# Gated routed expert and two shared MLPs with a reaction-diffusion step

A Trainium2 kernel in raw Bass, and a series of changes to it. Each change is traced through the code, then its result is given.

The kernel runs 55 passes of eight 128-wide hidden chunks on the tensor engine: two fp32 passes over the first token of each sample, 21 expert units of gathered samples, and 32 shared passes over 16 tiles. Weights arrive raw in fp32 and are cut into a high half by the scalar engine and a low half by a subtraction, counted on `w_hi` and `w_lo`; the hidden values of the expert and shared passes are split in the same way. The second product accumulates in four PSUM banks, which the scalar and vector engines evacuate into `EO` from pass 2 on. The sync engine loads samples and tiles and stores unit results to a scratch tensor, while GpSimd loads the unit weights. Semaphores order the engines against one another, and buffers made after the `early` stack closes reuse the space of the unit weights.

## The inputs

The reference program's inputs, by name, type and shape:

~~~text
x: float32 [128, 64, 256]
itok_B_0_2: int32 [128]
condB_zX: float32 [128]
condB_zY: float32 [128]
condB_zR: float32 [128]
L0_cond_wi: float32 [5, 256, 1024]
L0_cond_wo: float32 [5, 1024, 256]
L0_cond_swi: float32 [2, 256, 1024]
L0_cond_swo: float32 [2, 1024, 256]
L0_cond_g1: float32 [768, 256]
L0_cond_g2: float32 [256, 3]
~~~

## The kernel

This version passes the check below. Parts that the changes do not touch are left out, as marked.

~~~python
from contextlib import ExitStack
import concourse.bass as bass
from concourse import mybir
F32 = mybir.dt.float32
F32R = mybir.dt.float32r
I32 = mybir.dt.int32
ALU = mybir.AluOpType
ACT = mybir.ActivationFunctionType
AX_X = mybir.AxisListType.X
NS, S, D, F, E = 128, 64, 256, 1024, 5
NC = F // 128
NBIG, NSMALL = 14, 7
NU = NBIG + NSMALL
NSLOT = 8 * NBIG + 4 * NSMALL
NT = NS // 8
HRING = 3
NH = 4
LAG = 2
ROWS_AT = 3
LAST_ORDER = (0, 3, 1, 2)
PRE, EXP, SH = "pre", "exp", "sh"
PASSES = ([(PRE, i) for i in range(2)] + [(EXP, u) for u in range(NU)] +
          [(SH, 2 * t + b) for t in range(NT) for b in range(2)])
FIRST = 2 + NU
NP = len(PASSES)
CHUNKS = [(n, c) for n in range(NP) for c in range(NC)]
G = len(CHUNKS)
def width(n):
    kind, i = PASSES[n]
    return 128 if kind == PRE else 512 if kind == SH or i < NBIG else 256
def blocks(n):
    return width(n) // 128
def tile_of(n):
    kind, i = PASSES[n]
    return 0 if kind == PRE else 1 + i if kind == EXP else 1 + NU + i // 2
def block_order(n):
    return LAST_ORDER if n == NP - 1 else range(blocks(n))
ACC = {}
# ... lines 39 to 41 left out
def acc_before(n, j):
    return max([ACC[m, j] for m in range(n) if (m, j) in ACC], default=0)
def tile_parts(n, c):
    if n == 0 or n >= FIRST - 1:
        return []
    tile = tile_of(n) + 1
    big = tile <= NBIG
    if c == 4:
        return [(tile, 0 if big else None)]
    return [(tile, 1)] if c == 5 and big else []
T_ORDER = ["counts"]
# ... lines 53 to 66 left out
T_AT = {key: i + 1 for i, key in enumerate(T_ORDER)}
XT_ORDER = [key for key in T_ORDER if isinstance(key, tuple)]
XT_AT = {key: i + 1 for i, key in enumerate(XT_ORDER)}
def next_tile(n, c):
    if c != 4 or n < FIRST - 1 or n >= NP - 2:
        return None
    if n == FIRST - 1:
        return 0
    t, b = PASSES[n][1] // 2, PASSES[n][1] % 2
    return t + 1 if b == 1 else None
LAST_PASS = {tile_of(n): n for n in range(NP)}
def tile_last(tile):
    return (tile, 1) if (tile, 1) in T_AT else (tile, None)
FIRST_CUTS = {(0, 2): (0, 0), (0, 4): (0, 2), (0, 5): (0, 1), (0, 6): (0, 3), (0, 7): (1, 0), (1, 1): (1, 1), (1, 5): (2, 0),
              (1, 6): (2, 2), (2, 1): (2, 1), (2, 2): (2, 3), (2, 4): (1, 3), (2, 7): (1, 2)}
def cuts_at(n, c):
    out = [FIRST_CUTS[n, c]] if (n, c) in FIRST_CUTS else []
    if 2 <= n < 1 + NU and c in (2, 3, 5, 6):
        out.append((n + 1, {2: 0, 3: 2, 5: 1, 6: 3}[c]))
    return out
CUT_ORDER = [k for n, c in CHUNKS for k in cuts_at(n, c)]
CUT_HI = {k: i + 1 for i, k in enumerate(CUT_ORDER)}
CUT_LO = CUT_HI
def slots_of(u):
    return (8 * u, 8) if u < NBIG else (8 * NBIG + 4 * (u - NBIG), 4)
class Tally:
    def __init__(self, sem):
        self.sem = sem
        self.n = 0
    def up(self, k=1):
        self.n += k
        return self.sem, k
def cond_resid_program(nc, x, itok, zx, zy, zr, wi, wo, swi, swo, g1, g2, out):
    eo_d = nc.dram_tensor("eo_scratch", (NS + NSLOT, S, D), F32, kind="Internal").ap()
    ctx = ExitStack()
    with ctx:
        def sb(name, shape, dt=F32, c=ctx):
            return c.enter_context(nc.sbuf_tensor(name, shape, dt))
        def sem(name):
            return ctx.enter_context(nc.semaphore(name))
        SWH = [sb(f"swh{i}", [128, 2, F], F32R) for i in range(2)]
        SWL = [sb(f"swl{i}", [128, 2, F], F32R) for i in range(2)]
        SWO = [sb(f"swo{i}", [128, NC, 2 * D], F32R) for i in range(2)]
        HH = sb("hh", [128, NH, 512], F32R)
        HL = sb("hl", [128, NH, 512], F32R)
        XH = [sb(f"xh{i}", [128, 1024], F32R) for i in range(2)]
        XL = [sb(f"xl{i}", [128, 1024], F32R) for i in range(2)]
        XF = sb("xf", [128, 2, 128])
        HF = sb("hf", [128, NH, 128])
        XS = [sb(f"xs{i}", [128, 4, D]) for i in range(2)]
        EO = [sb(f"eo{i}", [128, 4, D]) for i in range(2)]
# ... lines 118 to 142 left out
        WB = sb("wb", [128, 6, NT])
        NZ = sb("nz", [128, NT])
        C2 = sb("c2", [128, NT])
        with ExitStack() as early:
            EWH = [sb(f"ewh{i}", [128, 2, F], F32R, early) for i in range(2)]
            EWL = [sb(f"ewl{i}", [128, 2, F], F32R, early) for i in range(2)]
            EWO = [sb(f"ewo{i}", [128, NC, 2 * D], F32R, early) for i in range(2)]
            RW = [sb(f"rw{i}", [128, 1024], F32, early) for i in range(4)]
        EI = [sb(f"ei{i}", [128, 4, D]) for i in range(2)]
        Y = [sb(f"y{i}", [128, 6, D]) for i in range(2)]
        SS = sb("ss", [128, 4, D])
        QQ = sb("qq", [128, 4, D])
        OT = [sb(f"ot{i}", [128, 4, D]) for i in range(2)]
# ... lines 156 to 161 left out
        hbank = [ctx.enter_context(nc.psum_tensor(f"hbank{i}", [128, 512], F32)) for i in range(HRING)]
        tbank = ctx.enter_context(nc.psum_tensor("tbank", [128, 512], F32))
        acc = [ctx.enter_context(nc.psum_tensor(f"acc{i}", [128, 512], F32)) for i in range(4)]
# ... lines 165 to 174 left out
        x0_prod = sem("x0_prod")
        x0_done = sem("x0_done")
        w_in = [[sem(f"w_in{i}{p}") for p in range(4)] for i in range(2)]
        u_in = [sem(f"u_in{p}") for p in range(4)]
        w_hi = sem("w_hi")
        w_lo = sem("w_lo")
        xb_in = [sem(f"xb_in{i}") for i in range(2)]
        xz_done = sem("xz_done")
        xt_hi = sem("xt_hi")
        xt_lo = sem("xt_lo")
        x_in = [sem(f"x_in{i}") for i in range(2)]
        eo_out = [sem(f"eo_out{i}") for i in range(2)]
        dve_seq = sem("dve_seq")
# ... lines 188 to 198 left out
        XB, XZ = RW[0:2], RW[2]
        def unit_cols(a):
            return a[:].rearrange("p (k n) -> p k n", k=2)
        def tile_cols(a, k):
            return a[:].rearrange("p (j k n) -> p j k n", j=4, k=2)[:, :, k, :]
        def col(a):
            return a.rearrange("(p a) -> p a", a=1)
        def weights(n):
            kind, i = PASSES[n]
            if kind == EXP:
                return EWH[i % 2], EWL[i % 2], EWO[i % 2]
            return SWH[i % 2], SWL[i % 2], SWO[i % 2]
        def weight_set(n):
            kind, i = PASSES[n]
            return 2 + i if kind == EXP else i % 2
        def raw(ws, p):
            flat = (QQ, OT[0], EO[1], EO[0])[p][:].rearrange("q j d -> q (j d)") if ws == 1 else RW[p][:]
            return flat.rearrange("q (k f) -> q k f", k=2) if p < 2 else flat.rearrange("q (c d) -> q c d", c=4)
        def cut_parts(ws, p):
            wh, wl, woc = weights(ws)
            if p < 2:
                return wh[:, :, p * 512:(p + 1) * 512], wl[:, :, p * 512:(p + 1) * 512]
            cs = slice((p - 2) * 4, (p - 1) * 4)
            return woc[:, cs, 0:D], woc[:, cs, D:2 * D]
        def cut_done(ws, p):
            return w_lo, CUT_LO[ws, p]
        def piece_src(a, b, p):
            return a[:, :, p * 512:(p + 1) * 512] if p < 2 else b[:, (p - 2) * 4:(p - 1) * 4, :]
        def h_free(g):
            n, c = CHUNKS[g]
            if c == NC - 1:
                return acc_done, ACC[n, list(block_order(n))[-1]]
            return h_used, g + 1 - n
        def inner(t):
            return Y[t % 2][:, 1:5, :]
        def out_rows(a, t):
            return a[8 * t:8 * t + 8, :, :].rearrange("b (p j) d -> (b p) (j d)", j=4)
        x_slot = [0, 0]
        X_VAL = {}
# ... lines 238 to 241 left out
        ST_VAL = {}
# ... lines 243 to 245 left out
        AT = {}
        block = ctx.enter_context(nc.Block())
        @block.vector
        def _(e):
            V = Tally(dve_seq)
            def T(i):
                return tmp[:, i:i + 1]
            e.memset(cols[:, 1:2], 1.0).then_inc(*V.up())
            e.memset(rows6[:, 3:5, 0:1], 0.0).then_inc(*V.up())
            e.wait_ge(consts, 1)
            e.tensor_scalar(pid[:, 1:2], pid[:, 0:1], 7, None, ALU.bitwise_and).then_inc(*V.up())
            e.tensor_scalar(pid[:, 2:3], pid[:, 0:1], 3, None, ALU.logical_shift_right).then_inc(*V.up())
            e.wait_ge(dve_seq, V.n)
            e.tensor_copy(pidf[:], pid[:]).then_inc(*V.up())
# ... lines 260 to 270 left out
            e.wait_ge(consts, 3)
            e.tensor_scalar(oneh[:], rowi[:, 0:E], cols[:, 2:3], None, ALU.is_equal).then_inc(*V.up())
            AT["oneh"] = V.n
            e.wait_ge(t_prod, T_AT["counts"])
            e.tensor_copy(rows6[:, 5, :], tbank[:, 0:E]).then_inc(*V.up())
            e.wait_ge(dve_seq, V.n)
# ... lines 277 to 287 left out
            def first_units():
                for k in range(1, E):
                    e.wait_ge(dve_seq, V.n)
                    e.tensor_tensor(rows6[:, 3:5, k:k + 1], rows6[:, 3:5, k - 1:k], rows6[:, 1:3, k - 1:k],
                                    ALU.add).then_inc(*V.up())
                e.wait_ge(dve_seq, V.n)
                e.tensor_tensor(T(3), rows6[:, 3, E - 1:E], rows6[:, 1, E - 1:E], ALU.add).then_inc(*V.up())
                e.tensor_tensor(pick[:], rows6[:, 1:6, :], oneh[:].unsqueeze(1).to_broadcast([128, 5, E]),
                                ALU.mult).then_inc(*V.up())
                e.wait_ge(dve_seq, V.n)
                e.tensor_reduce(picked[:], pick[:], AX_X, ALU.add).then_inc(*V.up())
            pairs, before, odd, rank = (picked[:, a:a + 1] for a in (0, 2, 3, 4))
            def own_rank():
                e.wait_ge(dve_seq, V.n)
                e.tensor_copy(ranki[:, 0:1], rank).then_inc(*V.up())
                e.wait_ge(dve_seq, V.n)
                e.tensor_scalar(ranki[:, 1:2], ranki[:, 0:1], 2, None, ALU.logical_shift_right).then_inc(*V.up())
                e.wait_ge(dve_seq, V.n)
                e.tensor_copy(T(4), ranki[:, 1:2]).then_inc(*V.up())
# ... lines 307 to 310 left out
                e.wait_ge(dve_seq, V.n)
                e.tensor_tensor(T(8), T(6), T(7), ALU.subtract).then_inc(*V.up())
            def own_slot():
                e.scalar_tensor_tensor(T(9), pairs, 2.0, T(4), ALU.mult, ALU.is_gt).then_inc(*V.up())
                e.wait_ge(dve_seq, V.n)
                e.tensor_tensor(T(10), T(8), T(9), ALU.mult).then_inc(*V.up())
                e.wait_ge(dve_seq, V.n)
                e.tensor_tensor(T(11), T(10), T(7), ALU.add).then_inc(*V.up())
                e.wait_ge(dve_seq, V.n)
                e.scalar_tensor_tensor(T(12), T(11), 4.0, T(5), ALU.mult, ALU.add).then_inc(*V.up())
                e.wait_ge(dve_seq, V.n)
                e.tensor_scalar(msel[:], rowi[:], T(12), None, ALU.is_equal).then_inc(*V.up())
                AT["msel"] = V.n
            def slot_table():
                e.wait_ge(t_prod, T_AT["rows"])
                e.tensor_copy(rowf[:].rearrange("p a n -> p (a n)"), tbank[0:1, 0:2 * NSLOT]).then_inc(*V.up())
                e.tensor_copy(tab[:, 2, :], tbank[0:1, 2 * NSLOT:3 * NSLOT]).then_inc(t_free, 1)
                e.wait_ge(dve_seq, V.n)
                e.tensor_copy(tab[:, 0, :], rowf[:, 0, :]).then_inc(*V.up())
                AT["samples"] = V.n
                e.wait_ge(consts, 7)
                e.scalar_tensor_tensor(rowf[:, 1, :], rowf[:, 1, :], 0.5, outdef[:],
                                       ALU.is_lt, ALU.mult).then_inc(*V.up())
                e.wait_ge(dve_seq, V.n)
                e.tensor_tensor(tab[:, 1, :], rowf[:, 0, :], rowf[:, 1, :], ALU.add).then_inc(*V.up())
                AT["targets"] = V.n
            def tile_low(tile, k):
                hi, lo = unit_cols(XH[tile % 2]), unit_cols(XL[tile % 2])
                e.wait_ge(t_hi, XT_AT[tile, k])
                if k is None:
                    e.tensor_tensor(lo[:, :, 0:256], tbank[:].rearrange("p (k n) -> p k n", k=2),
                                    hi[:, :, 0:256].bitcast(F32), ALU.subtract).then_inc(t_free, 1)
                else:
                    e.tensor_tensor(lo[:, k, :], tbank[:], hi[:, k, :].bitcast(F32),
                                    ALU.subtract).then_inc(t_free, 1)
            def turn_tile(t):
                if t == 0:
                    e.wait_ge(*cut_done(1 + NU, 2))
                else:
                    e.wait_ge(xt_lo, t)
                e.wait_ge(xb_in[t % 2], 256 * (t // 2 + 1))
                e.transpose(XZ[:], XB[t % 2][:]).then_inc(xz_done, 1)
            def tile_low_whole(t):
                tile = 1 + NU + t
                e.wait_ge(xt_hi, t + 1)
                e.tensor_tensor(XL[tile % 2][:], XZ[:], XH[tile % 2][:].bitcast(F32), ALU.subtract).then_inc(xt_lo, 1)
            def gate_masks():
                e.tensor_scalar(mask16[:], rowi[:, 0:NT], pidf[:, 2:3], None, ALU.is_equal).then_inc(*V.up())
                e.tensor_scalar(selb[:], b8[:], pidf[:, 1:2], None, ALU.is_equal).then_inc(*V.up())
                e.wait_ge(z_in, 48)
                e.wait_ge(dve_seq, V.n)
                for a in range(3, 6):
                    e.tensor_scalar(wx[:, a, :], mask16[:], vals[:, a:a + 1], None, ALU.mult).then_inc(*V.up())
            def gate_softmax():
                e.wait_ge(t_prod, T_AT["logits"])
                e.tensor_copy(sm[:, 0:3], tbank[:, 0:3]).then_inc(t_free, 1)
                e.wait_ge(t_free, T_AT["logits"])
                e.tensor_reduce(sm[:, 3:4], sm[:, 0:3], AX_X, ALU.max).then_inc(*V.up())
                e.wait_ge(dve_seq, V.n)
                e.tensor_scalar(sm[:, 4:5], sm[:, 3:4], -1.0, None, ALU.mult).then_inc(*V.up())
                AT["minus max"] = V.n
                e.wait_ge(gate_exp, 1)
# ... lines 373 to 375 left out
                e.wait_ge(dve_seq, V.n)
                e.tensor_scalar(vals[:, 0:3], sm[:, 5:8], sm[:, 9:10], None, ALU.mult).then_inc(*V.up())
                e.wait_ge(dve_seq, V.n)
                for a in range(3):
                    e.tensor_scalar(wx[:, a, :], mask16[:], vals[:, a:a + 1], None, ALU.mult).then_inc(*V.up())
                AT["gates"] = V.n
            def gate_spread():
                e.wait_ge(t_prod, T_AT["spread"])
                e.tensor_copy(WB[:].rearrange("p a t -> p (a t)"), tbank[:, 0:6 * NT]).then_inc(t_free, 1)
                e.wait_ge(t_free, T_AT["spread"])
                e.tensor_scalar(NZ[:], WB[:, 5, :], -1.0, None, ALU.mult).then_inc(*V.up())
                e.tensor_tensor(C2[:], WB[:, 3, :], WB[:, 4, :], ALU.add).then_inc(*V.up())
                e.wait_ge(dve_seq, V.n)
                e.tensor_scalar(C2[:], C2[:], -2.0, 1.0, ALU.mult, ALU.add).then_inc(*V.up())
                e.wait_ge(dve_seq, V.n)
                e.tensor_tensor(C2[:], C2[:], WB[:, 5, :], ALU.add).then_inc(*V.up())
                AT["wb"] = V.n
            def hidden_low(g):
# ... lines 394 to 396 left out
                if PASSES[n][0] == PRE:
                    e.wait_ge(h_prod, g + 1)
                    if g >= NH:
                        e.wait_ge(*h_free(g - NH))
                    e.tensor_scalar(HF[:, g % NH, :], bank[:, 0:128], 0.0, None, ALU.max).then_inc(h_lo, 1)
                    return
                e.wait_ge(h_hi, g + 1 - 2 * NC)
                e.scalar_tensor_tensor(HL[:, g % NH, 0:w], bank[:, 0:w], 0.0, HH[:, g % NH, 0:w].bitcast(F32),
                                       ALU.max, ALU.subtract).then_inc(h_lo, 1)
            def evacuate(n):
                kind, i = PASSES[n]
                if kind == PRE:
                    e.wait_ge(acc_done, ACC[n, 0])
                    e.tensor_copy(S01[:, i, :], acc[0][:, 0:D]).then_inc(acc_free, 1)
                    return
                for j in block_order(n):
                    e.wait_ge(acc_hi, ACC[n, j] - 2)
                    if kind == EXP:
                        dst = EO[i % 2][:, j, :]
                        e.tensor_tensor(dst, acc[j][:, D:2 * D], dst, ALU.add).then_inc(acc_free, 1)
                    else:
                        t, b = i // 2, i % 2
                        dst = EO[b][:, j, :]
                        e.scalar_tensor_tensor(dst, acc[j][:, D:2 * D], WB[:, 1 + b, t:t + 1], dst,
                                               ALU.mult, ALU.add).then_inc(acc_free, 1)
                    if n == NP - 1:
                        y = inner(NT - 1)[:, j, :]
                        e.wait_ge(acc_free, ACC[n, j])
                        e.wait_ge(dve_seq, V.n)
                        e.tensor_tensor(y, y, EO[1][:, j, :], ALU.add).then_inc(*V.up())
                        AT["last", j] = V.n
            def cut_low(ws, p):
                hi, lo = cut_parts(ws, p)
                e.wait_ge(w_hi, CUT_HI[ws, p])
                e.tensor_tensor(lo, raw(ws, p), hi.bitcast(F32), ALU.subtract).then_inc(w_lo, 1)
            def residual(t):
                tile = 1 + NU + t
                e.wait_ge(ei_in[t % 2], 16 * (t // 2 + 1))
                e.wait_ge(x_in[tile % 2], X_VAL[tile])
                e.wait_ge(dve_seq, V.n)
                e.scalar_tensor_tensor(inner(t), EI[t % 2][:], WB[:, 0, t:t + 1], XS[tile % 2][:],
                                       ALU.mult, ALU.add).then_inc(*V.up())
                AT["residual", t] = V.n
            def add_shared(t, b):
                n = FIRST + 2 * t + b
                e.wait_ge(acc_free, ACC[n, 3])
                e.wait_ge(dve_seq, V.n)
                e.tensor_tensor(inner(t), inner(t), EO[b][:], ALU.add).then_inc(*V.up())
                AT["shared", t, b] = V.n
            def lap_x(t):
                y = inner(t)
                e.wait_ge(dve_seq, V.n)
                e.tensor_tensor(SS[:, :, 1:D - 1], y[:, :, 0:D - 2], y[:, :, 2:D], ALU.add).then_inc(*V.up())
                e.tensor_scalar(SS[:, :, 0:D:D - 1], y[:, :, 1:D:D - 3], 2.0, None, ALU.mult).then_inc(*V.up())
            def react(t):
                e.wait_ge(quad, t + 1)
                e.wait_ge(dve_seq, V.n)
                e.tensor_tensor(QQ[:], QQ[:], inner(t), ALU.mult).then_inc(*V.up())
            def add_x(t):
                e.wait_ge(dve_seq, V.n)
                e.scalar_tensor_tensor(QQ[:], SS[:], WB[:, 3, t:t + 1], QQ[:], ALU.mult,
                                       ALU.add).then_inc(*V.up())
            def lap_y(t):
                y = Y[t % 2]
                e.wait_ge(halo_in[t % 2], 96 * (t // 2 + 1))
                e.wait_ge(dve_seq, V.n)
                e.tensor_tensor(SS[:], y[:, 0:4, :], y[:, 2:6, :], ALU.add).then_inc(*V.up())
            def result(t):
                if t >= 2:
                    e.wait_ge(o_out[t % 2], 16 * (t // 2))
                e.wait_ge(dve_seq, V.n)
                e.scalar_tensor_tensor(OT[t % 2][:], SS[:], WB[:, 4, t:t + 1], QQ[:], ALU.mult,
                                       ALU.add).then_inc(*V.up())
                AT["result", t] = V.n
# ... lines 471 to 487 left out
            for g in range(G + LAG):
# ... lines 489 to 498 left out
                if (n, c) == (2, 6):
                    e.wait_ge(t_prod, T_AT["gate s"])
                    e.tensor_copy(gT[:, 2:6, :].rearrange("p a n -> p (a n)"), tbank[:]).then_inc(t_free, 1)
                if (n, c) == (FIRST, 3):
                    gate_masks()
                if (n, c) == (FIRST, 6):
                    e.wait_ge(t_prod, T_AT["gate e"])
                    e.tensor_copy(gT[:, 0:2, :].rearrange("p a n -> p (a n)"), tbank[:, 0:256]).then_inc(t_free, 1)
                if (n, c) == (FIRST, 7):
                    e.wait_ge(t_prod, T_AT["hidden"])
                    e.tensor_scalar(z1[:].rearrange("p a n -> p (a n)"), tbank[:, 0:256], 0.0, None,
                                    ALU.max).then_inc(t_free, 1)
                if (n, c) == (FIRST + 1, 0):
                    gate_softmax()
# ... lines 513 to 520 left out
                if (n, c) == (0, 2):
                    own_slot()
                if g >= LAG and CHUNKS[g - LAG][1] == NC - 1:
                    evacuate(CHUNKS[g - LAG][0])
                if g < G:
                    for ws, p in cuts_at(n, c):
                        cut_low(ws, p)
                if FIRST <= n < NP:
                    t, b = PASSES[n][1] // 2, PASSES[n][1] % 2
                    if b == 1 and c == 2:
                        residual(t)
                    if b == 1 and c == 3:
                        add_shared(t, 0)
# ... lines 534 to 548 left out
        def _(e):
# ... lines 550 to 553 left out
            e.wait_ge(consts, 5)
            e.wait_ge(x_in[0], X_VAL[0])
            e.transpose(acc[1][:, 0:128], XS[0][:, 0, 0:128], ident[:])
            e.transpose(acc[1][:, 128:256], XS[0][:, 0, 128:256], ident[:]).then_inc(x0_prod, 1)
            def slot_rows():
                e.wait_ge(t_free, T_AT["rows"] - 1)
                e.wait_ge(dve_seq, AT["msel"])
                for a in range(2):
                    e.matmul(tbank[0:1, a * NSLOT:(a + 1) * NSLOT], cols[:, a:a + 1], msel[:], start=True, stop=True)
                e.matmul(tbank[0:1, 2 * NSLOT:3 * NSLOT], cols[:, 2:3], msel[:], start=True,
                         stop=True).then_inc(t_prod, 1)
            def transposes(tile, k):
                src = XS[tile % 2]
                e.wait_ge(t_free, T_AT[tile, k] - 1)
                e.wait_ge(x_in[tile % 2], X_VAL[tile])
                if k is None:
                    for kk, j in ((0, 0), (0, 1), (1, 0)):
# ... lines 571 to 577 left out
            def gate_hidden():
                e.wait_ge(t_free, T_AT["hidden"] - 1)
                e.wait_ge(g_in, 32)
                for m in range(2):
                    for k in range(6):
                        i = e.matmul(tbank[:, m * 128:(m + 1) * 128], g1s[:, k, m * 128:(m + 1) * 128], gT[:, k, :],
                                     start=(k == 0), stop=(k == 5))
                i.then_inc(t_prod, 1)
# ... lines 586 to 620 left out
            def second_product(g):
                n, c = CHUNKS[g]
                last = c == NC - 1
                e.wait_ge(h_lo, g + 1)
                if PASSES[n][0] == PRE:
                    if c == 0 and n > 0:
                        e.wait_ge(acc_free, acc_before(n, 0))
                    if c % 4 == 0:
                        e.wait_ge(w_in[n][2 + c // 4], 16)
                    e.matmul(acc[0][:, 0:D], HF[:, g % NH, :], raw(n, 2 + c // 4)[:, c % 4, :],
                             start=(c == 0), stop=last).then_inc(acc_done if last else h_used, 1)
                    return
                woc = weights(n)[2]
                if c % 4 == 0:
                    e.wait_ge(*cut_done(weight_set(n), 2 + c // 4))
                order = list(block_order(n))
                for j in order:
                    js = slice(j * 128, (j + 1) * 128)
                    if c == 0 and acc_before(n, j):
                        e.wait_ge(acc_free, acc_before(n, j))
                    e.matmul(acc[j][:, 0:2 * D], HH[:, g % NH, js], woc[:, c, :], start=(c == 0), stop=False)
                    m = e.matmul(acc[j][:, D:2 * D], HL[:, g % NH, js], woc[:, c, 0:D], start=False, stop=last)
                    if last:
                        m.then_inc(acc_done, 1)
                    elif j == order[-1]:
                        m.then_inc(h_used, 1)
            for g in range(G + LAG):
# ... lines 648 to 653 left out
                if (n, c) == (2, 6):
                    e.wait_ge(t_free, T_AT["gate s"] - 1)
                    e.wait_ge(acc_free, ACC[1, 0])
                    for a in range(2):
# ... lines 658 to 661 left out
                if (n, c) == (FIRST, 6):
                    e.wait_ge(t_free, T_AT["gate e"] - 1)
                    e.wait_ge(e0_in, 16)
                    e.transpose(tbank[:, 0:128], E0[:, 0:128], ident[:])
# ... lines 666 to 668 left out
                if (n, c) == (FIRST + 1, 0):
                    e.wait_ge(t_free, T_AT["logits"] - 1)
                    e.matmul(tbank[:, 0:3], z1[:, 0, :], g2s[:, 0, :], start=True, stop=False)
                    e.matmul(tbank[:, 0:3], z1[:, 1, :], g2s[:, 1, :], start=False, stop=True).then_inc(t_prod, 1)
                if (n, c) == (FIRST + 1, 1):
                    e.wait_ge(t_free, T_AT["spread"] - 1)
                    e.wait_ge(dve_seq, AT["gates"])
                    e.matmul(tbank[:, 0:6 * NT], selb[:], wx[:].rearrange("p a t -> p (a t)"), start=True,
                             stop=True).then_inc(t_prod, 1)
                if g < G:
                    first_product(g)
                if g >= LAG:
                    second_product(g - LAG)
        @block.scalar
        def _(e):
            regs = [e.alloc_register(f"first{k}") for k in range(4)]
            e.dma_start(itk[:], col(itok)).then_inc(itok_in, 16)
            def tile_high(tile, k):
                hi = unit_cols(XH[tile % 2])
                e.wait_ge(t_prod, T_AT[tile, k])
                if tile >= 3:
                    e.wait_ge(h_prod, (LAST_PASS[tile - 2] + 1) * NC)
                if k is None:
                    e.activation(hi[:, :, 0:256], tbank[:].rearrange("p (k n) -> p k n", k=2),
                                 ACT.Copy).then_inc(t_hi, 1)
                else:
                    e.activation(hi[:, k, :], tbank[:], ACT.Copy).then_inc(t_hi, 1)
            def tile_high_whole(t):
                tile = 1 + NU + t
                e.wait_ge(xz_done, t + 1)
                e.wait_ge(h_prod, (LAST_PASS[tile - 2] + 1) * NC)
                e.activation(XH[tile % 2][:], XZ[:], ACT.Copy).then_inc(xt_hi, 1)
            def hidden_high(g):
                n, c = CHUNKS[g]
                w = width(n)
                e.wait_ge(h_prod, g + 1)
                if g >= 2 * NC + NH:
                    e.wait_ge(*h_free(g - NH))
                e.activation(HH[:, g % NH, 0:w], hbank[g % HRING][:, 0:w], ACT.Relu).then_inc(h_hi, 1)
            def evacuate(n):
                kind, i = PASSES[n]
                for j in block_order(n):
                    if kind == EXP:
                        if j == 0 and i < 2:
                            e.wait_ge(*cut_done(1, 3 - i))
                        if j == 0 and i >= 2:
                            e.wait_ge(eo_out[i % 2], ST_VAL[i - 2])
                        e.wait_ge(acc_done, ACC[n, j])
                        e.activation(EO[i % 2][:, j, :], acc[j][:, 0:D], ACT.Copy).then_inc(acc_hi, 1)
                        continue
                    t, b = i // 2, i % 2
                    if j == 0 and t == 0:
                        e.wait_ge(eo_out[b], ST_VAL[NU - 1 if (NU - 1) % 2 == b else NU - 2])
                        e.wait_ge(t_free, T_AT["spread"])
                    if j == 0 and t >= 1:
                        e.wait_ge(dve_seq, AT["shared", t - 1, b])
                    e.wait_ge(acc_done, ACC[n, j])
                    e.activation(EO[b][:, j, :], acc[j][:, 0:D], ACT.Copy,
                                 scale=WB[:, 1 + b, t:t + 1]).then_inc(acc_hi, 1)
            def cut_high(ws, p):
                if ws < 2:
                    e.wait_ge(w_in[ws][p], 16)
                else:
                    e.wait_ge(u_in[p], 16 * (ws - 1))
                    if ws >= 4:
                        e.wait_ge(acc_done, ACC[ws - 2, blocks(ws - 2) - 1])
                e.activation(cut_parts(ws, p)[0], raw(ws, p), ACT.Copy).then_inc(w_hi, 1)
            def first_samples():
                e.wait_ge(t_free, T_AT["rows"])
                e.wait_ge(dve_seq, AT["samples"])
                for b in range(1, 8, 2):
                    e.reg_load(regs[b // 2], tab[0:1, 0, b:b + 1])
                    v = e.snap(regs[b // 2], min_val=0, max_val=NS - 1)
                    e.dma_start(XS[1][b:128:8, :, :], x[bass.ds(v, 1), :, :].rearrange("a (p j) d -> (a p) j d", p=16)) \
                        .then_inc(x_in[1], 16)
            def quadratic(t):
                e.wait_ge(dve_seq, AT["shared", t, 1])
                if t == 0:
                    e.wait_ge(dve_seq, AT["wb"])
                if t >= 1:
                    e.wait_ge(dve_seq, AT["result", t - 1])
                e.activation(QQ[:], inner(t), ACT.Identity, scale=NZ[:, t:t + 1], bias=C2[:, t:t + 1]).then_inc(quad, 1)
            for g in range(G + LAG):
# ... lines 752 to 761 left out
                    hidden_high(g)
                if g >= LAG and CHUNKS[g - LAG][1] == NC - 1 and PASSES[CHUNKS[g - LAG][0]][0] != PRE:
                    evacuate(CHUNKS[g - LAG][0])
                if g < G:
                    for ws, p in cuts_at(n, c):
                        cut_high(ws, p)
                if (n, c) == (0, NC - 1):
                    first_samples()
                if FIRST < n < NP and PASSES[n][1] % 2 == 0 and c == 2:
                    quadratic(PASSES[n][1] // 2 - 1)
            t = NT - 1
            for j in LAST_ORDER:
                e.wait_ge(dve_seq, AT["last", j])
                e.wait_ge(dve_seq, AT["result", t - 1])
# ... lines 776 to 778 left out
        def _(e):
            reg = e.alloc_register("expert")
            e.iota(pid[:, 0:1], [[1, 1]], base=0, channel_multiplier=1).then_inc(consts, 1)
            e.memset(ones[:], 1.0).then_inc(consts, 1)
            e.iota(rowi[:], [[1, NSLOT]], base=0, channel_multiplier=0,
                   allow_small_or_imprecise_dtypes=True).then_inc(consts, 1)
            e.wait_ge(consts, 3)
            e.affine_select(out=ltri[:], in_=ones[:], compare_op=ALU.is_ge, fill=0.0, base=-1,
                            pattern=[[1, 128]], channel_multiplier=-1).then_inc(consts, 1)
            e.affine_select(out=ident[:], in_=ones[:], compare_op=ALU.is_equal, fill=0.0, base=0,
                            pattern=[[-1, 128]], channel_multiplier=1).then_inc(consts, 1)
            e.iota(b8[:], [[1, 8], [0, 16]], base=0, channel_multiplier=0,
                   allow_small_or_imprecise_dtypes=True).then_inc(consts, 1)
            e.iota(outdef[:], [[1, NSLOT]], base=NS, channel_multiplier=0,
                   allow_small_or_imprecise_dtypes=True).then_inc(consts, 1)
            def load_unit(u, pieces):
                ws = 2 + u
                e.reg_load(reg, tab[0:1, 2, slots_of(u)[0]:slots_of(u)[0] + 1])
                v = e.snap(reg, min_val=0, max_val=E - 1)
                a = wi[bass.ds(v, 1), :, :].rearrange("a (k p) f -> p (a k) f", p=128)
                b = wo[bass.ds(v, 1), :, :].rearrange("a (c p) d -> p (a c) d", p=128)
                for p in pieces:
                    e.wait_ge(*cut_done(0 if ws == 2 else ws - 1, p))
                    if ws == 2:
                        g = 3 if p in (0, 2) else 7
                        if p < 2:
                            e.wait_ge(h_prod, g + 1)
                        else:
                            e.wait_ge(*h_free(g))
                    e.dma_start(raw(ws, p), piece_src(a, b, p)).then_inc(u_in[p], 16)
            e.wait_ge(t_free, T_AT["rows"])
            e.wait_ge(dve_seq, AT["samples"])
            load_unit(0, (0, 2, 1))
            load_unit(0, (3,))
            for u in range(1, NU):
                load_unit(u, (0, 2, 1, 3))
            t = NT - 1
            for j in LAST_ORDER:
                y = inner(t)[:, j, :]
                e.wait_ge(dve_seq, AT["last", j])
                e.wait_ge(dve_seq, AT["result", t - 1])
                e.tensor_tensor(SS[:, j, 1:D - 1], y[:, 0:D - 2], y[:, 2:D], ALU.add).then_inc(lapx, 1)
                e.tensor_tensor(SS[:, j, 0:D:D - 1], y[:, 1:D:D - 3], y[:, 1:D:D - 3], ALU.add).then_inc(lapx, 1)
        @block.sync
        def _(e):
            regs = [e.alloc_register(f"sample{k}") for k in range(4)]
            def table_value(row, slot, k, hi):
                e.reg_load(regs[k], tab[0:1, row, slot:slot + 1])
                return e.snap(regs[k], min_val=0, max_val=hi)
            def load_unit_x(u, part=None):
                tile = 1 + u
                s0, k = slots_of(u)
                if tile == 2:
                    e.wait_ge(x0_prod, 1)
                if tile >= 3:
                    e.wait_ge(t_prod, T_AT[tile_last(tile - 2)])
                for b in part or range(k):
                    v = table_value(0, s0 + b, b % 4, NS - 1)
                    e.dma_start(XS[tile % 2][b:128:k, 0:k // 2, :],
                                x[bass.ds(v, 1), :, :].rearrange("a (p j) d -> (a p) j d", p=128 // k)) \
                        .then_inc(x_in[tile % 2], 16)
            def store_unit(u):
                s0, k = slots_of(u)
                n = 2 + u
                e.wait_ge(acc_free, ACC[n, blocks(n) - 1])
                for b in range(k):
                    v = table_value(1, s0 + b, b % 4, NS + NSLOT - 1)
                    e.dma_start(eo_d[bass.ds(v, 1), :, :].rearrange("a (p j) d -> (a p) j d", p=128 // k),
                                EO[u % 2][b:128:k, 0:k // 2, :]).then_inc(eo_out[u % 2], 16)
            def load_tile_x(t):
                tile = 1 + NU + t
                if t < 2:
                    e.wait_ge(t_prod, T_AT[tile_last(tile - 2)])
                else:
                    e.wait_ge(dve_seq, AT["residual", t - 2])
                e.dma_start(XS[tile % 2][:].rearrange("p j d -> p (j d)"), out_rows(x, t)).then_inc(x_in[tile % 2], 16)
            def load_tile_blocks(t):
                if t == 0:
                    e.wait_ge(*cut_done(1 + NU, 0))
                if t == 1:
                    e.wait_ge(*cut_done(1 + NU, 1))
                if t >= 2:
                    e.wait_ge(xz_done, t - 1)
                to = XB[t % 2][:].rearrange("p (j n) -> p j n", n=128)
                for q in range(4):
                    rows = x[8 * t + 2 * q:8 * t + 2 * q + 2, :, :].rearrange("b (m j) (k d) -> (b m) (j k) d", j=4, k=2)
                    for a in range(4):
                        e.dma_start(to[32 * a:32 * a + 32, :, 32 * q:32 * q + 32],
                                    rows[:, :, 32 * a:32 * a + 32]).then_inc(xb_in[t % 2], 16)
            def load_tile_eo(t):
                if t >= 2:
                    e.wait_ge(dve_seq, AT["residual", t - 2])
                e.dma_start(EI[t % 2][:].rearrange("p j d -> p (j d)"), out_rows(eo_d, t)).then_inc(ei_in[t % 2], 16)
            def shifted(t):
                y = Y[t % 2]
                for a, b in ((0, 112), (112, 127)):
                    e.dma_start(y[a + 1:b + 1, 0, :], y[a:b, 4, :]).then_inc(halo_in[t % 2], 16)
                    e.dma_start(y[a:b, 5, :], y[a + 1:b + 1, 1, :]).then_inc(halo_in[t % 2], 16)
            def halos(t):
                e.wait_ge(dve_seq, AT["shared", t, 1])
                shifted(t)
            def reflected(t):
                y = Y[t % 2]
                e.wait_ge(halo_in[t % 2], 96 * (t // 2) + 64)
                e.dma_start(y[0:128:16, 0, :], y[0:128:16, 2, :]).then_inc(halo_in[t % 2], 16)
                e.dma_start(y[15:128:16, 5, :], y[15:128:16, 3, :]).then_inc(halo_in[t % 2], 16)
            e.dma_start(XS[0][:, 0, :], x[:, 0, :]).then_inc(x_in[0], 16)
            for i in range(2):
                for p in (0, 2, 1, 3):
                    src = piece_src(swi[i].rearrange("(k p) f -> p k f", p=128),
                                    swo[i].rearrange("(c p) d -> p c d", p=128), p)
                    e.dma_start(raw(i, p), src).then_inc(w_in[i][p], 16)
            e.wait_ge(t_free, T_AT["rows"])
            e.wait_ge(dve_seq, AT["samples"])
            load_unit_x(0, range(0, 8, 2))
            load_unit_x(1)
            for a, z in enumerate((zx, zy, zr)):
                e.dma_start(vals[:, 3 + a:4 + a], col(z)).then_inc(z_in, 16)
            e.dma_start(g2s[:], g2.rearrange("(k p) d -> p k d", p=128)).then_inc(g_in, 16)
            e.wait_ge(dve_seq, AT["targets"])
            for u in range(NU):
                if u + 2 < NU:
                    load_unit_x(u + 2)
                elif u + 2 == NU:
                    load_tile_x(0)
                if u == NU - 1:
                    load_tile_blocks(0)
                if u >= 1:
                    store_unit(u - 1)
            store_unit(NU - 1)
            e.wait_ge(eo_out[0], ST_VAL[NU - 1 if NU % 2 else NU - 2])
            e.wait_ge(eo_out[1], ST_VAL[NU - 2 if NU % 2 else NU - 1])
            e.dma_start(E0[:], eo_d[0:NS, 0, :]).then_inc(e0_in, 16)
            e.dma_start(g1s[:], g1.rearrange("(k p) d -> p k d", p=128)).then_inc(g_in, 16)
            load_tile_eo(0)
# ... lines 914 to 921 left out
                    load_tile_x(t + 1)
                    load_tile_eo(t + 1)
                e.wait_ge(dve_seq, AT["result", t - 1])
                e.dma_start(out_rows(out, t - 1),
                            OT[(t - 1) % 2][:].rearrange("p j d -> p (j d)")).then_inc(o_out[(t - 1) % 2], 16)
            t = NT - 1
            e.wait_ge(dve_seq, AT["last", 3])
            shifted(t)
            e.wait_ge(dve_seq, AT["last", 1])
            e.wait_ge(dve_seq, AT["last", 2])
            reflected(t)
            for a in range(2):
                e.wait_ge(dve_seq, AT["result", t, a])
                e.dma_start(out_rows(out, t)[:, 2 * a * D:(2 * a + 2) * D],
# ... lines 936 to 938 left out
_INS = ["x", "itok_B_0_2", "condB_zX", "condB_zY", "condB_zR", "L0_cond_wi", "L0_cond_wo", "L0_cond_swi",
        "L0_cond_swo", "L0_cond_g1", "L0_cond_g2"]
def kernel(**inputs):
# ... lines 942 to 946 left out
    for name in _INS:
        a = np.ascontiguousarray(inputs[name])
        arrays[f"in_{name}"] = a
        args.append(nc.dram_tensor(f"in_{name}", a.shape, mybir.dt.from_np(a.dtype), kind="ExternalInput").ap())
    args.append(nc.dram_tensor("out_0", (NS, S, D), F32, kind="ExternalOutput").ap())
# ... lines 952 to 955 left out
~~~

## The check

Each version is built for the chip and then run in the instruction-level simulator with its race detector on. The run must end, and the outputs must be finite and agree with the reference within bounds. A version can fail by a data race (a PSUM bank conflict among them), a semaphore race, a deadlock, NaN or inf, wrong values, a read of memory that it has not written, or a refusal by the build. The simulator fills memory that was never written with NaN and refuses most reads of bytes that still belong to an earlier tile.

## Change 1, to the kernel above

~~~diff
--- before.py
+++ after.py
@@ -77,16 +77,25 @@
 LAST_PASS = {tile_of(n): n for n in range(NP)}
 def tile_last(tile):
     return (tile, 1) if (tile, 1) in T_AT else (tile, None)
-FIRST_CUTS = {(0, 2): (0, 0), (0, 4): (0, 2), (0, 5): (0, 1), (0, 6): (0, 3), (0, 7): (1, 0), (1, 1): (1, 1), (1, 5): (2, 0),
-              (1, 6): (2, 2), (2, 1): (2, 1), (2, 2): (2, 3), (2, 4): (1, 3), (2, 7): (1, 2)}
+SHARED_CUTS = {(0, 0): (0, 0), (0, 2): (0, 2), (0, 4): (0, 1), (0, 6): (0, 3), (0, 7): (1, 0), (1, 1): (1, 1),
+               (1, 2): (1, 2), (1, 3): (1, 3)}
+UNIT_CUTS = {(1, 5): [(2, 0)], (1, 6): [(2, 2)], (2, 1): [(2, 1)]}
+POOL_CUTS = ((0, 0), (0, 2))
 def cuts_at(n, c):
-    out = [FIRST_CUTS[n, c]] if (n, c) in FIRST_CUTS else []
+    if (n, c) in SHARED_CUTS:
+        return [SHARED_CUTS[n, c]]
+    if (n, c) in UNIT_CUTS:
+        return UNIT_CUTS[n, c]
+    out = []
     if 2 <= n < 1 + NU and c in (2, 3, 5, 6):
         out.append((n + 1, {2: 0, 3: 2, 5: 1, 6: 3}[c]))
+    if (n, c) == (2, 2):
+        out.append((2, 3))
     return out
 CUT_ORDER = [k for n, c in CHUNKS for k in cuts_at(n, c)]
 CUT_HI = {k: i + 1 for i, k in enumerate(CUT_ORDER)}
-CUT_LO = CUT_HI
+CUT_LO = {k: i + 1 for i, k in enumerate([k for k in CUT_ORDER if k not in POOL_CUTS])}
+CUT_LO_POOL = {k: i + 1 for i, k in enumerate(POOL_CUTS)}
 def slots_of(u):
     return (8 * u, 8) if u < NBIG else (8 * NBIG + 4 * (u - NBIG), 4)
 class Tally:
@@ -178,6 +187,7 @@
         u_in = [sem(f"u_in{p}") for p in range(4)]
         w_hi = sem("w_hi")
         w_lo = sem("w_lo")
+        w_lo_pool = sem("w_lo_pool")
         xb_in = [sem(f"xb_in{i}") for i in range(2)]
         xz_done = sem("xz_done")
         xt_hi = sem("xt_hi")
@@ -221,7 +231,7 @@
             cs = slice((p - 2) * 4, (p - 1) * 4)
             return woc[:, cs, 0:D], woc[:, cs, D:2 * D]
         def cut_done(ws, p):
-            return w_lo, CUT_LO[ws, p]
+            return (w_lo_pool, CUT_LO_POOL[ws, p]) if (ws, p) in POOL_CUTS else (w_lo, CUT_LO[ws, p])
         def piece_src(a, b, p):
             return a[:, :, p * 512:(p + 1) * 512] if p < 2 else b[:, (p - 2) * 4:(p - 1) * 4, :]
         def h_free(g):
@@ -524,7 +534,8 @@
                     evacuate(CHUNKS[g - LAG][0])
                 if g < G:
                     for ws, p in cuts_at(n, c):
-                        cut_low(ws, p)
+                        if (ws, p) not in POOL_CUTS:
+                            cut_low(ws, p)
                 if FIRST <= n < NP:
                     t, b = PASSES[n][1] // 2, PASSES[n][1] % 2
                     if b == 1 and c == 2:
@@ -681,7 +692,6 @@
                     second_product(g - LAG)
         @block.scalar
         def _(e):
-            regs = [e.alloc_register(f"first{k}") for k in range(4)]
             e.dma_start(itk[:], col(itok)).then_inc(itok_in, 16)
             def tile_high(tile, k):
                 hi = unit_cols(XH[tile % 2])
@@ -733,14 +743,6 @@
                     if ws >= 4:
                         e.wait_ge(acc_done, ACC[ws - 2, blocks(ws - 2) - 1])
                 e.activation(cut_parts(ws, p)[0], raw(ws, p), ACT.Copy).then_inc(w_hi, 1)
-            def first_samples():
-                e.wait_ge(t_free, T_AT["rows"])
-                e.wait_ge(dve_seq, AT["samples"])
-                for b in range(1, 8, 2):
-                    e.reg_load(regs[b // 2], tab[0:1, 0, b:b + 1])
-                    v = e.snap(regs[b // 2], min_val=0, max_val=NS - 1)
-                    e.dma_start(XS[1][b:128:8, :, :], x[bass.ds(v, 1), :, :].rearrange("a (p j) d -> (a p) j d", p=16)) \
-                        .then_inc(x_in[1], 16)
             def quadratic(t):
                 e.wait_ge(dve_seq, AT["shared", t, 1])
                 if t == 0:
@@ -765,8 +767,6 @@
                 if g < G:
                     for ws, p in cuts_at(n, c):
                         cut_high(ws, p)
-                if (n, c) == (0, NC - 1):
-                    first_samples()
                 if FIRST < n < NP and PASSES[n][1] % 2 == 0 and c == 2:
                     quadratic(PASSES[n][1] // 2 - 1)
             t = NT - 1
@@ -806,6 +806,10 @@
                         else:
                             e.wait_ge(*h_free(g))
                     e.dma_start(raw(ws, p), piece_src(a, b, p)).then_inc(u_in[p], 16)
+            for ws, p in POOL_CUTS:
+                hi, lo = cut_parts(ws, p)
+                e.wait_ge(w_hi, CUT_HI[ws, p])
+                e.tensor_tensor(lo, raw(ws, p), hi.bitcast(F32), ALU.subtract).then_inc(w_lo_pool, 1)
             e.wait_ge(t_free, T_AT["rows"])
             e.wait_ge(dve_seq, AT["samples"])
             load_unit(0, (0, 2, 1))
@@ -832,7 +836,7 @@
                     e.wait_ge(x0_prod, 1)
                 if tile >= 3:
                     e.wait_ge(t_prod, T_AT[tile_last(tile - 2)])
-                for b in part or range(k):
+                for b in range(k):
                     v = table_value(0, s0 + b, b % 4, NS - 1)
                     e.dma_start(XS[tile % 2][b:128:k, 0:k // 2, :],
                                 x[bass.ds(v, 1), :, :].rearrange("a (p j) d -> (a p) j d", p=128 // k)) \
@@ -890,7 +894,7 @@
                     e.dma_start(raw(i, p), src).then_inc(w_in[i][p], 16)
             e.wait_ge(t_free, T_AT["rows"])
             e.wait_ge(dve_seq, AT["samples"])
-            load_unit_x(0, range(0, 8, 2))
+            load_unit_x(0)
             load_unit_x(1)
             for a, z in enumerate((zx, zy, zr)):
                 e.dma_start(vals[:, 3 + a:4 + a], col(z)).then_inc(z_in, 16)
~~~

The change reorders the early weight cuts, moves the low halves in `POOL_CUTS` to GpSimd under a new semaphore `w_lo_pool`, and has the sync engine load all of unit 0's samples. Two things are to be checked: whether every reader of a cut waits on the semaphore and count that cover it, and whether `raw(1, p)` stays intact until its last cut has read it.

`CUT_ORDER` now begins (0, 0), (0, 2), (0, 1), (0, 3), so GpSimd waits for `w_hi` 1 and 2 and raises `w_lo_pool` to 1 and 2. The vector loop skips both under `if (ws, p) not in POOL_CUTS`, and `CUT_LO` leaves them out: (0, 1) is `w_lo` 1, (1, 2) is 5, (1, 3) is 6. `cut_done` returns the pool pair for exactly those two, and `load_unit` and `second_product` ask through it. Each low half has one writer, and the readers printed wait on that writer's count.

`raw(1, p)` is `QQ`, `OT[0]`, `EO[1]`, `EO[0]`. `EI`, `Y` and `SS` fill 24 KiB per partition, as `EWH` and `EWL[0]` did, so `QQ` and `OT[0]` lie on `EWL[1]`. Its first writer is cut (3, 0) at chunk (2, 2). The vector engine has then done cuts (1, 0) and (1, 1), each behind the scalar read, and `evacuate(1)` at (2, 1) has waited for pass 1. `EO` is overwritten only after `e.wait_ge(*cut_done(1, 3 - i))`, counts 6 and 5, and `acc_done`. All four pieces survive their last read. The sync engine now issues the eight copies of unit 0 that two engines issued before, so `x_in[1]` still gains 128.

Verdict: it passes the check.

Result: the version passed the check.

## Change 2, on top of change 1

~~~diff
--- before.py
+++ after.py
@@ -468,7 +468,7 @@
                                        ALU.add).then_inc(*V.up())
             def lap_y(t):
                 y = Y[t % 2]
-                e.wait_ge(halo_in[t % 2], 96 * (t // 2 + 1))
+                e.wait_ge(halo_in[t % 2], 64 * (t // 2 + 1))
                 e.wait_ge(dve_seq, V.n)
                 e.tensor_tensor(SS[:], y[:, 0:4, :], y[:, 2:6, :], ALU.add).then_inc(*V.up())
             def result(t):
@@ -829,7 +829,7 @@
             def table_value(row, slot, k, hi):
                 e.reg_load(regs[k], tab[0:1, row, slot:slot + 1])
                 return e.snap(regs[k], min_val=0, max_val=hi)
-            def load_unit_x(u, part=None):
+            def load_unit_x(u):
                 tile = 1 + u
                 s0, k = slots_of(u)
                 if tile == 2:
@@ -873,17 +873,14 @@
                 if t >= 2:
                     e.wait_ge(dve_seq, AT["residual", t - 2])
                 e.dma_start(EI[t % 2][:].rearrange("p j d -> p (j d)"), out_rows(eo_d, t)).then_inc(ei_in[t % 2], 16)
-            def shifted(t):
+            def halos(t):
                 y = Y[t % 2]
-                for a, b in ((0, 112), (112, 127)):
-                    e.dma_start(y[a + 1:b + 1, 0, :], y[a:b, 4, :]).then_inc(halo_in[t % 2], 16)
-                    e.dma_start(y[a:b, 5, :], y[a + 1:b + 1, 1, :]).then_inc(halo_in[t % 2], 16)
-            def halos(t):
                 e.wait_ge(dve_seq, AT["shared", t, 1])
-                shifted(t)
+                e.dma_start(y[1:128, 0, :], y[0:127, 4, :]).then_inc(halo_in[t % 2], 16)
+                e.dma_start(y[0:127, 5, :], y[1:128, 1, :]).then_inc(halo_in[t % 2], 16)
             def reflected(t):
                 y = Y[t % 2]
-                e.wait_ge(halo_in[t % 2], 96 * (t // 2) + 64)
+                e.wait_ge(halo_in[t % 2], 64 * (t // 2) + 32)
                 e.dma_start(y[0:128:16, 0, :], y[0:128:16, 2, :]).then_inc(halo_in[t % 2], 16)
                 e.dma_start(y[15:128:16, 5, :], y[15:128:16, 3, :]).then_inc(halo_in[t % 2], 16)
             e.dma_start(XS[0][:, 0, :], x[:, 0, :]).then_inc(x_in[0], 16)
@@ -929,8 +926,10 @@
                 e.dma_start(out_rows(out, t - 1),
                             OT[(t - 1) % 2][:].rearrange("p j d -> p (j d)")).then_inc(o_out[(t - 1) % 2], 16)
             t = NT - 1
+            y = Y[t % 2]
             e.wait_ge(dve_seq, AT["last", 3])
-            shifted(t)
+            e.dma_start(y[1:128, 0, :], y[0:127, 4, :]).then_inc(halo_in[t % 2], 16)
+            e.dma_start(y[0:127, 5, :], y[1:128, 1, :]).then_inc(halo_in[t % 2], 16)
             e.wait_ge(dve_seq, AT["last", 1])
             e.wait_ge(dve_seq, AT["last", 2])
             reflected(t)
~~~

The change replaces the four shifted halo copies of a tile with two copies of 127 partitions each and rescales the `halo_in` thresholds. Two things are to be checked: whether every wait on `halo_in` matches the increments that precede it, the last tile included, and whether the two copies and `reflected` together write every halo row of `Y` in the required order.

Each tile now issues two shifted copies and two reflected ones, 4 × 16 = 64 on `halo_in[t % 2]`. `reflected` waits for `64 * (t // 2) + 32`, which is everything issued on that semaphore up to the two shifted copies, and `lap_y` waits for `64 * (t // 2 + 1)`. For the last tile, t = 15, seven earlier odd tiles leave 448; the inline copies raise 480 = 64 × 7 + 32, and `reflected` raises 512 = 64 × 8. The Trainium skill's page "DMA: Bandwidth & Descriptors" says that only a copy's full 16 means its data landed, so a sum of all increments cannot be met early.

The copies write row 0 of partitions 1 to 127 and row 5 of partitions 0 to 126, the union of the former ranges split at 112. `reflected` adds row 0 of partitions 0, 16, … and row 5 of 15, 31, …, 127, so every halo row has a writer. Where both write, the `halo_in` wait puts `reflected` second. In the last tile `AT["last", 3]` follows `AT["last", 0]` in `LAST_ORDER`, so source rows 1 and 4 are final before the copies read them.

Verdict: it passes the check.

Result: the version passed the check.

## Change 3, to the kernel above

~~~diff
--- before.py
+++ after.py
@@ -77,8 +77,8 @@
 LAST_PASS = {tile_of(n): n for n in range(NP)}
 def tile_last(tile):
     return (tile, 1) if (tile, 1) in T_AT else (tile, None)
-FIRST_CUTS = {(0, 2): (0, 0), (0, 4): (0, 2), (0, 5): (0, 1), (0, 6): (0, 3), (0, 7): (1, 0), (1, 1): (1, 1), (1, 5): (2, 0),
-              (1, 6): (2, 2), (2, 1): (2, 1), (2, 2): (2, 3), (2, 4): (1, 3), (2, 7): (1, 2)}
+FIRST_CUTS = {(0, 2): (0, 0), (0, 3): (0, 2), (0, 5): (0, 1), (0, 7): (0, 3), (1, 5): (2, 0), (1, 6): (2, 2),
+              (2, 1): (2, 1), (2, 2): (2, 3), (2, 4): (1, 3), (2, 7): (1, 2), (3, 1): (1, 0), (3, 4): (1, 1)}
 def cuts_at(n, c):
     out = [FIRST_CUTS[n, c]] if (n, c) in FIRST_CUTS else []
     if 2 <= n < 1 + NU and c in (2, 3, 5, 6):
~~~

The change reschedules entries of `FIRST_CUTS`, moving cuts (0, 2) and (0, 3) by one chunk and cuts (1, 0) and (1, 1) into pass 3. Two things are to be checked: whether `QQ` and `OT[0]` still hold the raw shared weights when those cuts read them, and whether `load_unit` still refills each `RW` buffer only after its cut is done.

`early` closes before `EI` is made. Per partition `EI`, `Y` and `SS` take 8 + 12 + 4 = 24 KiB, what `EWH` and `EWL[0]` took, so the 4 KiB each of `QQ` and `OT[0]` lie on the 8 KiB of `EWL[1]`. Cut (3, 0) at chunk (2, 2) writes columns 0 to 511 of both halves of `EWL[1]`. Cut (1, 0), which reads `raw(1, 0)`, that is `QQ`, now stands at (3, 1).

In `CUT_ORDER` (3, 0) is number 9, (1, 3) is 11 and (1, 0) is 15. At (3, 1) the scalar engine first runs `evacuate(2)`, whose `e.wait_ge(*cut_done(1, 3 - i))` holds until `w_lo` is 11. So `EWL[1]` is already written when `cut_high(1, 0)` reads `QQ`. Cut (1, 1) at (3, 4) meets the same fault in `OT[0]`, but later.

`load_unit(0, …)` waits for `cut_done(0, p)`, whose counts follow the new order as 1, 2, 3, 4, so the refill of `RW` holds. The read of `QQ` finds bytes that belong to `EWL[1]`; a chip would cut expert weights into `SWH[1]`.

Verdict: it reads memory that it has not written, or goes out of bounds.

Result: the version read memory that it had not written, or went out of bounds.

~~~text
RuntimeError: Attempt to read data for sbuf tensor qq (id: 67) accessed memory that's potentially conflicting with
  - ewl1 (line 104, 
~~~

## Change 4, on top of change 2

~~~diff
--- before.py
+++ after.py
@@ -354,9 +354,7 @@
                     e.tensor_tensor(lo[:, k, :], tbank[:], hi[:, k, :].bitcast(F32),
                                     ALU.subtract).then_inc(t_free, 1)
             def turn_tile(t):
-                if t == 0:
-                    e.wait_ge(*cut_done(1 + NU, 2))
-                else:
+                if t >= 1:
                     e.wait_ge(xt_lo, t)
                 e.wait_ge(xb_in[t % 2], 256 * (t // 2 + 1))
                 e.transpose(XZ[:], XB[t % 2][:]).then_inc(xz_done, 1)
~~~

The change drops the `cut_done(1 + NU, 2)` wait from `turn_tile` for tile 0 and keeps the `xt_lo` wait for later tiles. Two things are to be checked: whether the `xb_in` wait still orders all loads of `XB[0]` before the transpose, and whether every read of `RW[2]` by the cuts is ordered before the transpose writes `XZ`.

`load_tile_blocks(0)` issues 4 × 4 = 16 copies into `XB[0]`, each adding 16 to `xb_in[0]`, and `turn_tile(0)` still waits for `256 * (t // 2 + 1)` = 256. The next copies on that semaphore are tile 2's, which the sync engine issues only after `e.wait_ge(xz_done, t - 1)`, that is after the transpose of tile 0. So 256 means that all sixteen have landed.

`XZ` is `RW[2]`, last read by cut (22, 2): the scalar engine in `cut_high`, then the vector engine in `cut_low`, which waits for `w_hi` at `CUT_HI[22, 2]` and so follows the scalar read. `w_lo` is raised by `cut_low`, on the vector engine itself. In the version it starts from, the vector engine waited on that own count in `turn_tile(0)`; this could be met only if `cut_low(22, 2)` stands earlier in its own stream. The subtraction that reads `RW[2]`, at (21, 3), is known complete before the transpose that writes it, which `next_tile` puts at (22, 4): at step (22, 2) `second_product` waits for `cut_done` of (22, 2), only then does the tensor engine raise `h_prod` for (22, 3), `hidden_high` waits for that, and `hidden_low` at (22, 3), on the vector engine, waits for its `h_hi`.

Verdict: it passes the check.

Result: the version passed the check.

## Change 5, to the kernel above

~~~diff
--- before.py
+++ after.py
@@ -890,7 +890,7 @@
                     e.dma_start(raw(i, p), src).then_inc(w_in[i][p], 16)
             e.wait_ge(t_free, T_AT["rows"])
             e.wait_ge(dve_seq, AT["samples"])
-            load_unit_x(0, range(0, 8, 2))
+            load_unit_x(0)
             load_unit_x(1)
             for a, z in enumerate((zx, zy, zr)):
                 e.dma_start(vals[:, 3 + a:4 + a], col(z)).then_inc(z_in, 16)
@@ -925,8 +925,10 @@
                 e.dma_start(out_rows(out, t - 1),
                             OT[(t - 1) % 2][:].rearrange("p j d -> p (j d)")).then_inc(o_out[(t - 1) % 2], 16)
             t = NT - 1
+            y = Y[t % 2]
             e.wait_ge(dve_seq, AT["last", 3])
-            shifted(t)
+            e.dma_start(y[1:128, 0, :], y[0:127, 4, :]).then_inc(halo_in[t % 2], 16)
+            e.dma_start(y[0:127, 5, :], y[1:128, 1, :]).then_inc(halo_in[t % 2], 16)
             e.wait_ge(dve_seq, AT["last", 1])
             e.wait_ge(dve_seq, AT["last", 2])
             reflected(t)
~~~

The change makes the sync engine load all slots of unit 0 and replaces the last tile's `shifted` call with two 127-partition copies. Two things are to be checked: whether the last tile's increments of `halo_in` reach the thresholds its waiters use, and whether each slot of `XS[1]` is loaded once so that `x_in[1]` agrees with `X_VAL`.

For the last tile, t = 15, the seven earlier odd tiles leave `halo_in[1]` at 7 × 96 = 672. The two inline copies add 32, giving 704, while `reflected` still waits for `96 * (t // 2) + 64` = 736. The sync engine would stop there for good. That is a second fault, met only in the final tile; the other place is reached during pass 0.

`load_unit_x(0)` has `part` equal to `None`, so `for b in part or range(k):` covers slots 0 to 7 of `XS[1]`. The scalar block still calls `first_samples()` at chunk (0, 7), which copies slots 1, 3, 5 and 7 into `XS[1][b:128:8, :, :]`, the same bytes. For these copies both engines wait only for `t_free` at `T_AT["rows"]` and `AT["samples"]`, and for tile 1 `load_unit_x` waits on nothing more. The Trainium skill's page "DMA: Bandwidth & Descriptors" leaves only a waited completion semaphore to order two copies, and neither engine waits on `x_in[1]`. Four slots are written twice without order, and `x_in[1]` climbs to 12 × 16 = 192 where eight copies made 128.

Verdict: it fails with a data race.

Result: the version failed with a data race.

~~~text
RaceCondition: Single-core race (core 0)
WRITE(xs1) without proper synchronization with prior op WRITE(xs1) that updates x_in1 to 16, but this WRITE only waited on x_in1 >= 0. Both are SDMA packets (numbered per (queue, engine) ring, over the whole run, in the order their producers registered them): prior is packets on HWDGE queue of Activation (qActDynamicHW) engines 0,1,2,3,4,5,6,7,8,9,10,11,12,13,14,15 (#1 on engine 0); current is packets on HWDGE queue of SP (qSPDynamicHW) engines 0,1,2,3,4,5,6,7,8,9,10,11,12,13,14,15 (#10 on engine 0): different DMA queues, and nothing but a waited semaphore orders packets across queues. Remedy: [cut]
[cut]
~~~

## Change 6, on top of change 2

~~~diff
--- before.py
+++ after.py
@@ -787,7 +787,7 @@
                             pattern=[[1, 128]], channel_multiplier=-1).then_inc(consts, 1)
             e.affine_select(out=ident[:], in_=ones[:], compare_op=ALU.is_equal, fill=0.0, base=0,
                             pattern=[[-1, 128]], channel_multiplier=1).then_inc(consts, 1)
-            e.iota(b8[:], [[1, 8], [0, 16]], base=0, channel_multiplier=0,
+            e.iota(b8[:], [[0, 16], [1, 8]], base=0, channel_multiplier=0,
                    allow_small_or_imprecise_dtypes=True).then_inc(consts, 1)
             e.iota(outdef[:], [[1, NSLOT]], base=NS, channel_multiplier=0,
                    allow_small_or_imprecise_dtypes=True).then_inc(consts, 1)
@@ -858,7 +858,8 @@
                 e.dma_start(XS[tile % 2][:].rearrange("p j d -> p (j d)"), out_rows(x, t)).then_inc(x_in[tile % 2], 16)
             def load_tile_blocks(t):
                 if t == 0:
-                    e.wait_ge(*cut_done(1 + NU, 0))
+                    for p in range(3):
+                        e.wait_ge(*cut_done(1 + NU, p))
                 if t == 1:
                     e.wait_ge(*cut_done(1 + NU, 1))
                 if t >= 2:
~~~

The change swaps the two dimensions of the `b8` iota pattern and makes `load_tile_blocks(0)` wait for three cuts of the last unit. Two things are to be checked: whether `selb` built from `b8` gives each partition of `WB` the gates of the sample it holds, and whether the sync engine's added waits can be met before work that depends on its later stores.

`selb` is 1 where `b8` at column q equals `pidf[:, 1:2]`, the sample number's low three bits, and `mask16` is 1 where t equals the sample number shifted right by 3. The spread matmul therefore gives partition q of `WB` the values of sample 8t + b8[q]. `out_rows` puts eight samples of 16 partitions in a tile, so partition q holds sample 8t + q // 16. The pattern `[[1, 8], [0, 16]]` produced q // 16; `[[0, 16], [1, 8]]` produces q mod 8. Partition 1, which holds sample 8t, receives the gates of sample 8t + 1. The two agree on only 16 of 128 partitions, and `residual`, `evacuate`, `add_x` and `result` all scale by `WB`.

At u = 20 the sync engine waits for cuts (22, 0), (22, 1) and (22, 2), made at chunks (21, 2), (21, 5) and (21, 3), before `store_unit(19)`. Up to (21, 5) the scalar engine has evacuated through unit 18, which waits on `ST_VAL[16]`, a store already issued at u = 17. These waits are met, so the program ends, with most partitions gated by another sample's values.

Verdict: it gives wrong values.

Result: the version gave wrong values.

~~~text
output 0 (128, 64, 256): relative error 8.039e-01 (under 2e-2 is asked for); farthest at (79, 10, 52): -17.205398559570312 for 5.255901336669922
~~~

## Change 7, to the kernel above

~~~diff
--- before.py
+++ after.py
@@ -77,12 +77,20 @@
 LAST_PASS = {tile_of(n): n for n in range(NP)}
 def tile_last(tile):
     return (tile, 1) if (tile, 1) in T_AT else (tile, None)
-FIRST_CUTS = {(0, 2): (0, 0), (0, 4): (0, 2), (0, 5): (0, 1), (0, 6): (0, 3), (0, 7): (1, 0), (1, 1): (1, 1), (1, 5): (2, 0),
-              (1, 6): (2, 2), (2, 1): (2, 1), (2, 2): (2, 3), (2, 4): (1, 3), (2, 7): (1, 2)}
+SHARED_CUTS = {(0, 0): (0, 0), (0, 2): (0, 2), (0, 4): (0, 1), (0, 6): (0, 3), (0, 7): (1, 0), (1, 1): (1, 1),
+               (1, 2): (1, 2), (1, 3): (1, 3)}
+UNIT_CUTS = {(1, 5): [(2, 0)], (1, 6): [(2, 2)], (2, 1): [(2, 1)]}
+POOL_CUTS = ((0, 0), (0, 2))
 def cuts_at(n, c):
-    out = [FIRST_CUTS[n, c]] if (n, c) in FIRST_CUTS else []
+    if (n, c) in SHARED_CUTS:
+        return [SHARED_CUTS[n, c]]
+    if (n, c) in UNIT_CUTS:
+        return UNIT_CUTS[n, c]
+    out = []
     if 2 <= n < 1 + NU and c in (2, 3, 5, 6):
         out.append((n + 1, {2: 0, 3: 2, 5: 1, 6: 3}[c]))
+    if (n, c) == (2, 2):
+        out.append((2, 3))
     return out
 CUT_ORDER = [k for n, c in CHUNKS for k in cuts_at(n, c)]
 CUT_HI = {k: i + 1 for i, k in enumerate(CUT_ORDER)}
~~~

The change replaces `FIRST_CUTS` with `SHARED_CUTS` and `UNIT_CUTS`, defines `POOL_CUTS`, and so reorders the early cuts. Two things are to be checked: whether the scalar and vector engines issue the cuts in one order that agrees with `CUT_HI` and `CUT_LO`, and whether no cut waits for a `u_in` load that itself depends on a later cut.

Both engines run `for ws, p in cuts_at(n, c)` over ascending chunks, and `CUT_ORDER` is built by the same call over `CHUNKS`. The tables give eight shared cuts, (2, 0), (2, 2), (2, 1) and (2, 3) for unit 0, and 20 × 4 for sets 3 to 22: 92 keys, each once. The early returns drop nothing, since (2, 1) has c = 1, outside `(2, 3, 5, 6)`. `CUT_LO = CUT_HI` still stands and every low half stays on the vector engine, so both numberings match the issue order.

Set 2 is loaded after cuts (0, p), numbers 1 to 4, and cut as 9, 10, 11 and 13. At (2, 2) cut (3, 0), number 12, now precedes (2, 3), number 13. Its load waits for (2, 0), number 9, and stands on GpSimd behind the load of unit 0's last piece, which needs only cut (0, 3), number 4, and the end of pass 0. Cuts (3, 2), (3, 1) and (3, 3), numbers 14 to 16, wait for loads gated by 10, 11 and 13. Each needed cut is earlier, and (1, 0) and (1, 1), numbers 5 and 6, read `QQ` and `OT[0]` before (3, 0) writes over them.

Verdict: it passes the check.

Result: the version passed the check.
